# A change to a kernel

A Trainium2 kernel in raw Bass. Each change is traced through the code before it is run; then its result is given, and at the end why.

## The inputs

From the reference program:

~~~python
kernel_name = 'mk_conv_preact_d1_conv_nchw256_988218'
_drawn_inputs = setup_inputs
def setup_inputs(seed: int = 0):
    np.random.seed(seed)
    _w = jnp.asarray
    def _rec_inputs():
        import jax
        import jax.numpy as jnp
        _gk = jax.random.key(seed)
        x = -0.000125 + 0.9999 * jax.random.normal(jax.random.fold_in(_gk, 1), (8, 256, 128, 128), jnp.float32)
        return x
    x = _rec_inputs()
    def _L0_conv_setup():
        import jax, jax.numpy as jnp
        import numpy as np
        B, C, H, W = (8, 256, 128, 128)
        HEADS = 16
        HEADC = C // HEADS
        EPS = 1e-05
        def _layernorm(x, w, b):
            mean = jnp.mean(x, axis=-1, keepdims=True)
            std = jnp.std(x, axis=-1, keepdims=True, ddof=1)
            return (x - mean) / (std + EPS) * w + b
        key = jax.random.key(seed)
        k1, k2 = jax.random.split(key)
        x = jax.random.normal(k1, (B, C, H, W), dtype=jnp.float32)
        w_qkv = jax.random.normal(k2, (3 * C, C), dtype=jnp.float32) * (1.0 / np.sqrt(C))
        b_qkv = jnp.zeros((3 * C,), dtype=jnp.float32)
        kln_w = jnp.ones((HEADS, HEADC), dtype=jnp.float32)
        kln_b = jnp.zeros((HEADS, HEADC), dtype=jnp.float32)
        vln_w = jnp.ones((HEADS, HEADC), dtype=jnp.float32)
        vln_b = jnp.zeros((HEADS, HEADC), dtype=jnp.float32)
        return {'x': x, 'w_qkv': w_qkv, 'b_qkv': b_qkv, 'kln_w': kln_w, 'kln_b': kln_b, 'vln_w': vln_w, 'vln_b': vln_b}
    _L0_conv_all = _L0_conv_setup()
    _L0_conv_in = {k: v for k, v in _L0_conv_all.items() if k in ('w_qkv', 'b_qkv', 'kln_w', 'kln_b', 'vln_w', 'vln_b', )}
    del _L0_conv_all
    return {
        "x": x,
        "L0_conv_w_qkv": _L0_conv_in["w_qkv"],
        "L0_conv_b_qkv": _L0_conv_in["b_qkv"],
        "L0_conv_kln_w": _L0_conv_in["kln_w"],
        "L0_conv_kln_b": _L0_conv_in["kln_b"],
        "L0_conv_vln_w": _L0_conv_in["vln_w"],
        "L0_conv_vln_b": _L0_conv_in["vln_b"],
    }
def setup_inputs(seed=0):
    import zlib
    import numpy as np
    out = dict(_drawn_inputs(seed))
    spreads = {'L0_conv_b_qkv': (0.0, 0.1),
     'L0_conv_kln_w': (1.0, 0.2),
     'L0_conv_kln_b': (0.0, 0.1),
     'L0_conv_vln_w': (1.0, 0.2),
     'L0_conv_vln_b': (0.0, 0.1)}
    factors = {}
    for name, (base, spread) in spreads.items():
        noise = np.random.default_rng([zlib.crc32(name.encode()), seed]).standard_normal(out[name].shape)
        drawn = base * np.exp(spread * noise) if base else spread * noise
        out[name] = jnp.asarray(drawn.astype(out[name].dtype))
    for name, factor in factors.items():
        out[name] = (out[name] * factor).astype(out[name].dtype)
    return out
~~~

## The kernel

This version passes the check below.

~~~python
from contextlib import ExitStack
import concourse.bass as bass
from concourse import mybir
B, C, H, W = 8, 256, 128, 128
N = H * W
HEADS, D = 16, 16
J = D - 1
P = 128
HALVES = C // P
NG = 32
GROUP = C // NG
PAIR = 2 * 3 * D
PAIRS = HEADS // 2
GN_EPS, LN_EPS = 1e-5, 1e-5
KV = 2 * HEADS * J
TILE = 128
GT = 2
STEP = TILE * GT
UNIT = 2 * STEP
SLOT = 2 * UNIT
ISTEPS = N // STEP
IUNITS = N // UNIT
STEPS = B * ISTEPS
PACK = 32
LAG = 5
SHIFT = ISTEPS + LAG
ACC = 2
BATCH = 4
SINGLY = ISTEPS - BATCH
RING = 72
FREE = 8
KVS = 5
SIGS = 3
XAS = 3
XSS = 2
OUTS = 2
LAST_OUTS = STEPS - ISTEPS
STATS_OVER = 53
AGGR = STATS_OVER
MEAN = AGGR + 3
FOLD = 10
Y_SCALE = 64.0
W_SCALE = 1024.0
M_SCALE = 2048.0
TINY = 1e-30
C_MASK, C_AVG, C_KEPT = 0, 128, 256
C_HEL, C_QG, C_EG, C_QL, C_EL = 256, 316, 348, 380, 508
C_WIDTH = 636
fp32 = mybir.dt.float32
fp16 = mybir.dt.float16
ALU = mybir.AluOpType
ACT = mybir.ActivationFunctionType
AX = mybir.AxisListType
RMAX = bass.bass_isa.ReduceOp.max
def build(nc, x, w_qkv, b_qkv, kln_w, kln_b, vln_w, vln_b, consts, out):
    x_v = x.rearrange("b (a p) h w -> b p a (h w)", p=P)
    out_v = out.rearrange("b (a p) h w -> b p a (h w)", p=P)
    ctx = ExitStack()
    with ctx:
        def sb(name, shape, dt):
            return ctx.enter_context(nc.sbuf_tensor(name, shape, dt))
        def sem(name):
            return ctx.enter_context(nc.semaphore(name))
        ring = sb("ring", [P, RING, 2, HALVES, STEP], fp16)
        xa = sb("xa", [P, XAS, HALVES, UNIT], fp32)
        xs = sb("xs", [P, XSS, UNIT], fp32)
        o_sb = sb("o_sb", [P, OUTS, UNIT], fp32)
        kv = sb("kv", [P, KVS, GT, 2 * HEADS, D], fp32)
        sq = sb("sq", [P, GT * KV], fp32)
        sigma = sb("sigma", [P, SIGS, GT, 2 * HEADS], fp32)
        sig_kv = sb("sig_kv", [P, SIGS, GT, HEADS], fp32)
        w_hi = sb("w_hi", [P, HALVES, KV], fp16)
        w_lo = sb("w_lo", [P, HALVES, KV], fp16)
        bias = sb("bias", [P, KV], fp32)
        eps_h = sb("eps_h", [P, 2 * HEADS], fp32)
        tab = sb("tab", [P, C_KEPT], fp32)
        ident = sb("ident", [P, P], fp32)
        g_mat = sb("g_mat", [P, 2, C + 1], fp32)
        l_mat = sb("l_mat", [P, 2, P], fp32)
        l_sc = sb("l_sc", [P, 2, P], fp32)
        s_mat = sb("s_mat", [P, 2, P], fp32)
        u_mat = sb("u_mat", [P, 2, C + 1], fp32)
        m_hi = sb("m_hi", [P, 2, HALVES, P], fp16)
        m_lo = sb("m_lo", [P, 2, HALVES, P], fp16)
        stats = sb("stats", [P, HALVES, N // UNIT, 6], fp32)
        chan = sb("chan", [P, HALVES, 2], fp32)
        dev = sb("dev", [P, HALVES], fp32)
        dev2 = sb("dev2", [P, HALVES], fp32)
        gn_eps = sb("gn_eps", [P, 1], fp32)
        gl_max = sb("gl_max", [P, 4], fp32)
        gl_scale = sb("gl_scale", [P, 4], fp32)
        gl_inv = sb("gl_inv", [P, 4], fp32)
        row_scale = sb("row_scale", [P, 2], fp32)
        gmean = sb("gmean", [P, 2, HALVES], fp32)
        x_scale = sb("x_scale", [P, 2, HALVES], fp32)
        y_scale = sb("y_scale", [P, 2, HALVES], fp32)
        y_shift = sb("y_shift", [P, 2, HALVES], fp32)
        total = sb("total", [P, 2, HALVES], fp32)
        out_scale = sb("out_scale", [P, 2, HALVES], fp32)
        shift = sb("shift", [P, 2, HALVES], fp32)
        inv_total = sb("inv_total", [P, HALVES], fp32)
        f_row = sb("f_row", [P, HALVES], fp32)
        d_row = sb("d_row", [P, HALVES], fp32)
        words = ring[:, :, :, :, :].rearrange("p s l a t -> p (s l a t)").bitcast(fp32)
        room = words[:, 0:FREE * 2 * STEP]
        at = [0]
        def setup_room(rows, width):
            at[0] += width
            assert at[0] <= FREE * 2 * STEP
            return room[0:rows, at[0] - width:at[0]]
        tab2 = setup_room(P, C_WIDTH - C_KEPT)
        wt = setup_room(PAIR, PAIRS * (C + 1)).rearrange("p (t n) -> p t n", t=PAIRS)
        ones = setup_room(1, P)
        brow = setup_room(1, KV)
        klw = setup_room(PAIR, PAIRS)
        klb = setup_room(PAIR, PAIRS)
        lk = setup_room(PAIR, PAIRS * 32).rearrange("p (t n) -> p t n", t=PAIRS)
        vlw = setup_room(P, C)
        vlb = setup_room(P, C)
        wmax = setup_room(P, 3 * 32).rearrange("p (a n) -> p a n", a=3)
        amax = setup_room(P, 32)
        alpha = setup_room(P, 32)
        w0 = C_WIDTH - C_KEPT
        ws = room[:, w0:w0 + 3 * KV].rearrange("p (i n) -> p i n", i=3)
        lk2 = kv[0:PAIR, 0, :, :, :].rearrange("p a h j -> p (a h j)")[:, 0:PAIRS * 32]\
            .rearrange("p (t n) -> p t n", t=PAIRS)
        l_mat2 = kv[:, 1, :, :, :].rearrange("p a h j -> p (a h j)")[:, 0:2 * P].rearrange("p (g c) -> p g c", g=2)
        prod = ctx.enter_context(nc.psum_tensor("prod", [P, 4, 512], fp32))
        blend = ctx.enter_context(nc.psum_tensor("blend", [P, 2, 512], fp32))
        acc = ctx.enter_context(nc.psum_tensor("acc", [P, 512], fp32))
        small = ctx.enter_context(nc.psum_tensor("small", [P, 512], fp32))
        hel = tab2[0:PAIR, C_HEL - C_KEPT:C_HEL - C_KEPT + 60].rearrange("p (v x) -> p v x", v=2)
        avg = tab[:, C_AVG:C_AVG + P]
        mask = tab[:, C_MASK:C_MASK + P]
        consts_in = sem("consts_in")
        setup_cleared = sem("setup_cleared")
        setup_ident = sem("setup_ident")
        setup_lkw = sem("setup_lkw")
        setup_lkb = sem("setup_lkb")
        setup_lw = sem("setup_lw")
        setup_lb = sem("setup_lb")
        setup_l = sem("setup_l")
        setup_copied = sem("setup_copied")
        setup_alpha = sem("setup_alpha")
        setup_ws = sem("setup_ws")
        setup_hi = sem("setup_hi")
        setup_lo = sem("setup_lo")
        setup_inv = sem("setup_inv")
        setup_w = sem("setup_w")
        setup_g = sem("setup_g")
        setup_lk = sem("setup_lk")
        setup_amax = sem("setup_amax")
        setup_wmax = sem("setup_wmax")
        setup_brow = sem("setup_brow")
        setup_rows = sem("setup_rows")
        setup_scale = sem("setup_scale")
        act_setup = sem("act_setup")
        first_in = [sem(f"first_in{i}") for i in range(N // SLOT)]
        xa_in = [sem(f"xa_in{i}") for i in range(XAS)]
        xs_in = [sem(f"xs_in{i}") for i in range(XSS)]
        stored = [sem(f"stored{i}") for i in range(OUTS + XSS)]
        stats_done = sem("stats_done")
        chan_ready = sem("chan_ready")
        group_sum = sem("group_sum")
        std_ready = sem("std_ready")
        scale_ready = sem("scale_ready")
        normed = sem("normed")
        hi_ready = sem("hi_ready")
        split_ready = sem("split_ready")
        projected = sem("projected")
        biased = sem("biased")
        squared = sem("squared")
        summed = sem("summed")
        sigma_ready = sem("sigma_ready")
        pool_sig = sem("pool_sig")
        sig_kv_ready = sem("sig_kv_ready")
        inv_ready = sem("inv_ready")
        v_scaled = sem("v_scaled")
        kv_done = sem("kv_done")
        fold_ready = sem("fold_ready")
        fold_prod = sem("fold_prod")
        folded = sem("folded")
        s_ready = sem("s_ready")
        u_prod = sem("u_prod")
        u_ready = sem("u_ready")
        m_prod = sem("m_prod")
        m_ready = sem("m_ready")
        shift_prod = sem("shift_prod")
        shift_ready = sem("shift_ready")
        mixed = sem("mixed")
        evacuated = sem("evacuated")
        dve_step = sem("dve_step")
        block = ctx.enter_context(nc.Block())
        def first_slot(i):
            at = (FREE + 4 * i) * 2 * STEP
            return words[:, at:at + HALVES * SLOT].rearrange("p (a t) -> p a t", a=HALVES)
        def unit_x(v):
            if v < IUNITS:
                return first_slot(v // 2)[:, :, (v % 2) * UNIT:(v % 2 + 1) * UNIT]
            return xa[:, v % XAS, :, :]
        def step_x(s):
            return unit_x(s // 2)[:, :, (s % 2) * STEP:(s % 2 + 1) * STEP]
        def y_hi(s):
            return ring[:, s % RING, 0, :, :]
        def y_lo(s):
            return ring[:, s % RING, 1, :, :]
        def loads_of(v):
            return v // XAS - (IUNITS + (v - IUNITS) % XAS) // XAS + 1
        def out_place(k):
            if k < LAST_OUTS:
                return k % OUTS, k // OUTS
            i = (k - LAST_OUTS) % (OUTS + XSS)
            return i, (k - LAST_OUTS) // (OUTS + XSS) + (LAST_OUTS // OUTS if i < OUTS else 0)
        def out_at(k):
            i = out_place(k)[0]
            return o_sb[:, i, :] if i < OUTS else xs[:, i - OUTS, :]
        def batches(n):
            return n if n <= SINGLY else SINGLY + (n - SINGLY + BATCH - 1) // BATCH
        def chunks(j):
            n = 2 * IUNITS
            return range(n * min(j, STATS_OVER) // STATS_OVER, n * min(j + 1, STATS_OVER) // STATS_OVER)
        @block.sync
        def _(sp):
            for i in range(N // SLOT):
                if i == 4:
                    sp.wait_ge(consts_in, 16 * 10)
                sp.dma_start(first_slot(i), x_v[0, :, :, i * SLOT:(i + 1) * SLOT]).then_inc(first_in[i], 16)
            def load_unit(v):
                if v - XAS >= IUNITS:
                    sp.wait_ge(split_ready, 2 * (v - XAS) + 2)
                b, u = v // IUNITS, v % IUNITS
                sp.dma_start(xa[:, v % XAS, :, :], x_v[b, :, :, u * UNIT:(u + 1) * UNIT])\
                  .then_inc(xa_in[v % XAS], 16)
            def load_chunk(b, c):
                n = (b - 1) * 2 * IUNITS + c
                if n >= XSS:
                    sp.wait_ge(stats_done, 2 * IUNITS + n - XSS + 1)
                sp.dma_start(xs[:, n % XSS, :], x_v[b, :, c % 2, c // 2 * UNIT:(c // 2 + 1) * UNIT])\
                  .then_inc(xs_in[n % XSS], 16)
            def store(k):
                b, u, half = k // ISTEPS, k % ISTEPS // 2, k % 2
                sp.wait_ge(evacuated, k + 1)
                sp.dma_start(out_v[b, :, half, u * UNIT:(u + 1) * UNIT], out_at(k))\
                  .then_inc(stored[out_place(k)[0]], 16)
            for c in range(XSS):
                load_chunk(1, c)
            for s in range(STEPS + SHIFT):
                v = (s + 6) // 2
                if s % 2 == 0 and IUNITS <= v < B * IUNITS:
                    load_unit(v)
                b, j = (s + 1) // ISTEPS, (s + 1) % ISTEPS
                if b + 1 < B:
                    for c in chunks(j):
                        if b > 0 or c >= XSS:
                            load_chunk(b + 1, c)
                if s >= SHIFT:
                    store(s - SHIFT)
            for k in range(STEPS - OUTS - XSS, STEPS):
                i, before = out_place(k)
                sp.wait_ge(stored[i], 16 * (before + 1))
        @block.gpsimd
        def _(pool):
            nc.gpsimd.memset(ones, 1.0)
            nc.gpsimd.memset(klw, 0.0)
            nc.gpsimd.memset(klb, 0.0).then_inc(setup_cleared, 1)
            nc.gpsimd.memset(ident[:, :], 1.0).then_inc(setup_cleared, 1)
            pool.wait_ge(setup_cleared, 2)
            nc.gpsimd.affine_select(ident[:, :], ident[:, :], [[-1, P]], ALU.is_equal, 0.0, base=0,
                                    channel_multiplier=1).then_inc(setup_ident, 1)
            pool.wait_ge(consts_in, 16 * 10)
            qg = tab2[0:PAIR, C_QG - C_KEPT:C_QG - C_KEPT + 32]
            eg = tab2[0:PAIR, C_EG - C_KEPT:C_EG - C_KEPT + 32]
            wide = [PAIR, PAIRS, 32]
            nc.gpsimd.tensor_tensor(lk, qg[:, None, :].to_broadcast(wide), klw[:, :, None].to_broadcast(wide),
                                    ALU.mult).then_inc(setup_lkw, 1)
            nc.gpsimd.tensor_tensor(lk2, eg[:, None, :].to_broadcast(wide), klb[:, :, None].to_broadcast(wide),
                                    ALU.mult).then_inc(setup_lkb, 1)
            pool.wait_ge(setup_lkw, 1)
            pool.wait_ge(setup_lkb, 1)
            nc.gpsimd.tensor_tensor(lk, lk, lk2, ALU.add).then_inc(setup_lk, 1)
            ql = tab2[:, C_QL - C_KEPT:C_QL - C_KEPT + P]
            el = tab2[:, C_EL - C_KEPT:C_EL - C_KEPT + P]
            wide = [P, 2, P]
            nc.gpsimd.tensor_tensor(l_mat[:, :, :], ql[:, None, :].to_broadcast(wide),
                                    vlw.rearrange("p (g c) -> p g c", g=2), ALU.mult).then_inc(setup_lw, 1)
            nc.gpsimd.tensor_tensor(l_mat2, el[:, None, :].to_broadcast(wide),
                                    vlb.rearrange("p (g c) -> p g c", g=2), ALU.mult).then_inc(setup_lb, 1)
            pool.wait_ge(setup_lw, 1)
            pool.wait_ge(setup_lb, 1)
            nc.gpsimd.tensor_tensor(l_mat[:, :, :], l_mat[:, :, :], l_mat2, ALU.add).then_inc(setup_l, 1)
            pool.wait_ge(setup_wmax, 1)
            nc.gpsimd.partition_all_reduce(amax, wmax[:, 0, :], P, RMAX).then_inc(setup_amax, 1)
            pool.wait_ge(setup_alpha, 1)
            pool.wait_ge(setup_copied, 3)
            for i in range(3):
                w = ws[:, i, :].rearrange("p (h j) -> p h j", j=J)
                nc.gpsimd.tensor_tensor(w, w, alpha[:, :, None].to_broadcast([P, 2 * HEADS, J]),
                                        ALU.mult).then_inc(setup_ws, 1)
            for a in range(HALVES):
                pool.wait_ge(setup_hi, a + 1)
                nc.gpsimd.tensor_tensor(w_lo[:, a, :], ws[:, a, :], w_hi[:, a, :], ALU.subtract).then_inc(setup_lo, 1)
            def low(s):
                pool.wait_ge(hi_ready, s + 1)
                nc.gpsimd.tensor_tensor(y_lo(s), step_x(s), y_hi(s), ALU.subtract).then_inc(split_ready, 1)
            def sigmas(s):
                pool.wait_ge(sigma_ready, s + 1)
                i = s % KVS
                nc.gpsimd.tensor_tensor(kv[:, i, :, :, J], sigma[:, s % SIGS, :, :],
                                        eps_h[:, None, :].to_broadcast([P, GT, 2 * HEADS]),
                                        ALU.add).then_inc(pool_sig, 1)
                pool.wait_ge(pool_sig, s + 1)
                nc.gpsimd.tensor_tensor(sig_kv[:, s % SIGS, :, :], kv[:, i, :, 0:HEADS, J],
                                        kv[:, i, :, HEADS:, J], ALU.mult).then_inc(sig_kv_ready, 1)
            def scale_v(s):
                pool.wait_ge(inv_ready, s + 1)
                i = s % KVS
                v = kv[:, i, :, HEADS:, :]
                nc.gpsimd.tensor_tensor(v, v, sig_kv[:, s % SIGS, :, :, None].to_broadcast([P, GT, HEADS, D]),
                                        ALU.mult).then_inc(v_scaled, 1)
            low(0)
            low(1)
            for w in range(STEPS + 1):
                if w >= 1:
                    sigmas(w - 1)
                if w + 2 < STEPS:
                    low(w + 2)
                if w >= 1:
                    scale_v(w - 1)
        @block.scalar
        def _(act):
            act.dma_start(tab[:, :], consts[:, 0:C_KEPT]).then_inc(consts_in, 16)
            act.dma_start(tab2, consts[:, C_KEPT:]).then_inc(consts_in, 16)
            with nc.allow_non_contiguous_dma(reason="small parameters"):
                act.dma_start(wt[:, :, 0:C], w_qkv.rearrange("(t p) c -> p t c", p=PAIR)).then_inc(consts_in, 16)
                act.dma_start(wt[:, :, C:C + 1], b_qkv.rearrange("(t p one) -> p t one", p=PAIR, one=1)).then_inc(consts_in, 16)
                act.dma_start(vlw, vln_w.rearrange("(one h) d -> one (h d)", one=1).to_broadcast([P, C])).then_inc(consts_in, 16)
                act.dma_start(vlb, vln_b.rearrange("(one h) d -> one (h d)", one=1).to_broadcast([P, C])).then_inc(consts_in, 16)
                act.wait_ge(setup_cleared, 1)
                for row in range(2):
                    q0 = row * 3 * D
                    act.dma_start(klw[q0:q0 + D, :], kln_w.rearrange("(t r) d -> r d t", r=2)[row]).then_inc(consts_in, 16)
                    act.dma_start(klb[q0:q0 + D, :], kln_b.rearrange("(t r) d -> r d t", r=2)[row]).then_inc(consts_in, 16)
            act.wait_ge(setup_w, 1)
            nc.scalar.activation(brow, prod[0:1, 2, 0:KV], ACT.Copy).then_inc(setup_brow, 1)
            act.wait_ge(setup_g, 1)
            nc.scalar.activation(g_mat[:, 0, :], blend[:, 0, 0:C + 1], ACT.Copy).then_inc(act_setup, 1)
            nc.scalar.activation(g_mat[:, 1, :], blend[:, 1, 0:C + 1], ACT.Copy).then_inc(act_setup, 1)
            nc.scalar.activation(ws[:, 0, :], prod[:, 0, 0:KV], ACT.Copy).then_inc(setup_copied, 1)
            nc.scalar.activation(ws[:, 1, :], prod[:, 1, 0:KV], ACT.Copy).then_inc(setup_copied, 1)
            act.wait_ge(setup_w, 2)
            nc.scalar.activation(ws[:, 2, :], prod[:, 3, 0:KV], ACT.Copy).then_inc(setup_copied, 1)
            act.wait_ge(setup_ws, 3)
            for a in range(HALVES):
                nc.scalar.activation(w_hi[:, a, :], ws[:, a, :], ACT.Copy).then_inc(setup_hi, 1)
            nc.scalar.activation(bias[:, :], ws[:, 2, :], ACT.Copy, scale=Y_SCALE).then_inc(setup_hi, 1)
            def group_std(b):
                act.wait_ge(group_sum, 2 * b + 2)
                nc.scalar.activation(x_scale[:, b % 2, :], small[:, 0:HALVES], ACT.Sqrt,
                                     scale=1.0 / Y_SCALE ** 2, bias=gn_eps[:, 0:1]).then_inc(std_ready, 1)
            def normalise(v, a):
                b = v // IUNITS
                if v % IUNITS == 0 and a == 0:
                    act.wait_ge(scale_ready, b + 1)
                if v >= IUNITS:
                    act.wait_ge(xa_in[v % XAS], 16 * loads_of(v))
                t = unit_x(v)[:, a, :]
                nc.scalar.activation(t, t, ACT.Identity, scale=y_scale[:, b % 2, a:a + 1],
                                     bias=y_shift[:, b % 2, a:a + 1]).then_inc(normed, 1)
            def high(s):
                act.wait_ge(normed, 2 * (s // 2) + 2)
                if FREE <= s < RING:
                    act.wait_ge(split_ready, s - FREE + 4)
                if s >= RING:
                    act.wait_ge(mixed, (s - RING) // 2 * 2 + 2)
                nc.scalar.activation(y_hi(s), step_x(s), ACT.Copy).then_inc(hi_ready, 1)
            def squares(s):
                act.wait_ge(biased, s + 1)
                if s >= 1:
                    act.wait_ge(summed, s)
                nc.scalar.activation(sq[:, :].rearrange("p (t h j) -> p t h j", t=GT, j=J),
                                     kv[:, s % KVS, :, :, 0:J], ACT.Square).then_inc(squared, 1)
            def roots(s):
                act.wait_ge(summed, s + 1)
                t = sigma[:, s % SIGS, :, :]
                nc.scalar.activation(t, t, ACT.Sqrt, scale=1.0 / (D - 1)).then_inc(sigma_ready, 1)
            def evacuate(k):
                b, half = k // ISTEPS, k % 2
                if k % ISTEPS == 0:
                    act.wait_ge(shift_ready, b + 1)
                if k == LAST_OUTS:
                    act.wait_ge(stats_done, 2 * IUNITS * B)
                i, before = out_place(k)
                if before:
                    act.wait_ge(stored[i], 16 * before)
                act.wait_ge(mixed, k + 1)
                nc.scalar.activation(out_at(k), blend[:, half, :], ACT.Identity,
                                     scale=out_scale[:, b % 2, half:half + 1],
                                     bias=shift[:, b % 2, half:half + 1]).then_inc(evacuated, 1)
            def copy_u(b):
                act.wait_ge(u_prod, b + 1)
                nc.scalar.activation(u_mat[:, :, 0:C], small[:, :].rearrange("p (g c) -> p g c", g=2),
                                     ACT.Copy).then_inc(u_ready, 1)
                nc.scalar.activation(u_mat[:, :, C:C + 1], acc[:, 2 * P:2 * P + 2].rearrange("p (g c) -> p g c", g=2),
                                     ACT.Copy).then_inc(u_ready, 1)
            group_std(0)
            normalise(0, 0)
            high(0)
            high(1)
            normalise(1, 0)
            normalise(1, 1)
            high(2)
            normalise(2, 0)
            for w in range(STEPS + SHIFT - 1):
                b, j = w // ISTEPS, w % ISTEPS
                v, a = ((w + 5) // 2, 0) if w % 2 else ((w + 4) // 2, 1)
                if v < B * IUNITS:
                    normalise(v, a)
                if w < STEPS:
                    squares(w)
                if w + 1 >= SHIFT:
                    evacuate(w + 1 - SHIFT)
                if w + 3 < STEPS:
                    high(w + 3)
                if j == MEAN and b + 1 < B:
                    group_std(b + 1)
                if j == 1 and 1 <= b <= B:
                    copy_u(b - 1)
                if w < STEPS:
                    roots(w)
        @block.vector
        def _(dve):
            count = [0]
            def own(ins):
                count[0] += 1
                ins.then_inc(dve_step, 1)
                dve.wait_ge(dve_step, count[0])
            def first_stats(slots):
                for i in slots:
                    dve.wait_ge(first_in[i], 16)
                    for half in range(HALVES):
                        for h in range(SLOT // UNIT):
                            dve.bn_stats(stats[:, half, 2 * i + h, :],
                                         first_slot(i)[:, half, h * UNIT:(h + 1) * UNIT]).then_inc(stats_done, 1)
            dve.memset(acc[:, :], 0.0)
            dve.memset(gn_eps[:, :], GN_EPS / Y_SCALE ** 2)
            first_stats(range(0, 7))
            dve.wait_ge(setup_copied, 3)
            own(dve.tensor_reduce(wmax, ws.rearrange("p i (h j) -> p i h j", j=J), AX.X, ALU.max,
                                  apply_absolute_value=True))
            own(dve.tensor_tensor(wmax[:, 0, :], wmax[:, 0, :], wmax[:, 1, :], ALU.max))
            dve.tensor_tensor(wmax[:, 0, :], wmax[:, 0, :], wmax[:, 2, :], ALU.max).then_inc(setup_wmax, 1)
            dve.wait_ge(act_setup, 2)
            dve.wait_ge(setup_l, 1)
            own(dve.tensor_reduce(gl_max[:, 0:2], g_mat[:, :, 0:C], AX.X, ALU.max, apply_absolute_value=True))
            dve.tensor_reduce(gl_max[:, 2:4], l_mat[:, :, :], AX.X, ALU.max, apply_absolute_value=True).then_inc(setup_rows, 1)
            dve.wait_ge(setup_amax, 1)
            own(dve.tensor_scalar(amax, amax, TINY, None, ALU.max))
            own(dve.reciprocal(alpha, amax))
            own(dve.tensor_scalar(eps_h[:, :], alpha, LN_EPS * W_SCALE * Y_SCALE, None, ALU.mult))
            dve.tensor_scalar(alpha, alpha, W_SCALE, None, ALU.mult).then_inc(setup_alpha, 1)
            dve.wait_ge(setup_scale, 1)
            own(dve.tensor_scalar(gl_scale[:, :], small[:, 0:4], float(N), TINY, ALU.mult, ALU.max))
            own(dve.reciprocal(gl_inv[:, :], gl_scale[:, :]))
            own(dve.tensor_tensor(row_scale[:, :], gl_scale[:, 0:2], gl_scale[:, 2:4], ALU.mult))
            for g in range(2):
                dve.tensor_scalar(g_mat[:, g, :], g_mat[:, g, :], gl_inv[:, g:g + 1], None, ALU.mult)
                dve.tensor_scalar(l_mat[:, g, :], l_mat[:, g, :], gl_inv[:, 2 + g:3 + g], None, ALU.mult)
            def chunk_stats(b, c):
                n = (b - 1) * 2 * IUNITS + c
                dve.wait_ge(xs_in[n % XSS], 16 * (n // XSS + 1))
                dve.bn_stats(stats[:, c % 2, c // 2, :], xs[:, n % XSS, :]).then_inc(stats_done, 1)
            def channel_stats(b, a):
                if a == 0:
                    dve.wait_ge(stats_done, 2 * IUNITS * (b + 1))
                ins = dve.bn_aggr(chan[:, a, :], stats[:, a, :, :])
                if a == HALVES - 1:
                    ins.then_inc(chan_ready, 1)
            def group_mean(b):
                dve.wait_ge(group_sum, 2 * b + 1)
                own(dve.tensor_copy(gmean[:, b % 2, :], small[:, 0:HALVES]))
                own(dve.tensor_tensor(dev[:, :], chan[:, :, 0], gmean[:, b % 2, :], ALU.subtract))
                own(dve.tensor_tensor(dev2[:, :], dev[:, :], dev[:, :], ALU.mult))
                dve.tensor_tensor(dev[:, :], dev2[:, :], chan[:, :, 1], ALU.add).then_inc(chan_ready, 1)
            def group_scale(b):
                i = b % 2
                dve.wait_ge(std_ready, b + 1)
                own(dve.reciprocal(y_scale[:, i, :], x_scale[:, i, :]))
                dve.scalar_tensor_tensor(y_shift[:, i, :], gmean[:, i, :], -1.0, y_scale[:, i, :],
                                         ALU.mult, ALU.mult).then_inc(scale_ready, 1)
            def fold_rows(b):
                i = b % 2
                own(dve.scalar_tensor_tensor(total[:, i, :], x_scale[:, i, :], Y_SCALE, row_scale[:, :],
                                             ALU.mult, ALU.add))
                own(dve.reciprocal(inv_total[:, :], total[:, i, :]))
                own(dve.tensor_scalar(out_scale[:, i, :], total[:, i, :], 1.0 / (M_SCALE * Y_SCALE), None, ALU.mult))
                own(dve.scalar_tensor_tensor(f_row[:, :], row_scale[:, :], float(N), inv_total[:, :],
                                             ALU.mult, ALU.mult))
                own(dve.scalar_tensor_tensor(d_row[:, :], x_scale[:, i, :], Y_SCALE, inv_total[:, :],
                                             ALU.mult, ALU.mult))
                if b >= 1:
                    dve.wait_ge(shift_prod, b)
                dve.tensor_scalar(s_mat[:, 0, :], ident[:, :], f_row[:, 0:1], None, ALU.mult)
                dve.tensor_scalar(s_mat[:, 1, :], ident[:, :], f_row[:, 1:2], None, ALU.mult).then_inc(fold_ready, 1)
            def fold(b):
                dve.wait_ge(fold_prod, b + 1)
                dve.tensor_tensor(l_sc[:, :, :], l_mat[:, :, :],
                                  small[:, 0:2 * P].rearrange("p (g c) -> p g c", g=2), ALU.mult).then_inc(folded, 1)
            def add_bias(s):
                if s >= KVS:
                    dve.wait_ge(kv_done, batches(s - KVS + 1))
                dve.wait_ge(projected, s + 1)
                dve.tensor_tensor(
                    kv[:, s % KVS, :, :, 0:J],
                    prod[:, 2 * (s % 2):2 * (s % 2) + 2, 0:KV].rearrange("p t (h j) -> p t h j", j=J),
                    bias[:, :].rearrange("p (h j) -> p h j", j=J)[:, None, :, :].to_broadcast([P, GT, 2 * HEADS, J]),
                    ALU.add).then_inc(biased, 1)
            def sum_squares(s):
                dve.wait_ge(squared, s + 1)
                dve.tensor_reduce(sigma[:, s % SIGS, :, :],
                                  sq[:, :].rearrange("p (t h j) -> p t h j", t=GT, j=J),
                                  AX.X, ALU.add).then_inc(summed, 1)
            def invert(s):
                dve.wait_ge(sig_kv_ready, s + 1)
                dve.reciprocal(sig_kv[:, s % SIGS, :, :], sig_kv[:, s % SIGS, :, :]).then_inc(inv_ready, 1)
            def read_sums(b):
                dve.wait_ge(kv_done, batches(ISTEPS * (b + 1)))
                dve.tensor_tensor(s_mat[:, :, :], acc[:, 0:2 * P].rearrange("p (g c) -> p g c", g=2),
                                  mask[:, None, :].to_broadcast([P, 2, P]), ALU.mult).then_inc(s_ready, 1)
            def split_m(b):
                dve.wait_ge(m_prod, b + 1)
                for g in range(2):
                    part = small[:, g * (C + P):g * (C + P) + P]
                    own(dve.scalar_tensor_tensor(part, ident[:, :], d_row[:, g:g + 1], part, ALU.mult, ALU.add))
                if b >= 1:
                    dve.wait_ge(mixed, ISTEPS * b)
                hi = m_hi[:, :, :, :].rearrange("p g a c -> p (g a c)")
                lo = m_lo[:, :, :, :].rearrange("p g a c -> p (g a c)")
                own(dve.tensor_scalar(hi, small[:, :], M_SCALE, None, ALU.mult))
                dve.scalar_tensor_tensor(lo, small[:, :], M_SCALE, hi, ALU.mult, ALU.subtract).then_inc(m_ready, 1)
            def out_shift(b):
                i = b % 2
                dve.wait_ge(shift_prod, b + 1)
                own(dve.tensor_tensor(shift[:, i, :], acc[:, 2 * P + 2:2 * P + 4], total[:, i, :], ALU.mult))
                dve.tensor_tensor(shift[:, i, :], shift[:, i, :], gmean[:, i, :], ALU.add).then_inc(shift_ready, 1)
            first_stats(range(7, N // SLOT))
            for a in range(HALVES):
                channel_stats(0, a)
            group_mean(0)
            group_scale(0)
            dve.wait_ge(scale_ready, 1)
            first_half = unit_x(0)[:, 1, :]
            dve.tensor_scalar(first_half, first_half, gmean[:, 0, 1:2], y_scale[:, 0, 1:2],
                              ALU.subtract, ALU.mult).then_inc(normed, 1)
            for w in range(STEPS + 4):
                b, j = w // ISTEPS, w % ISTEPS
                if w < STEPS:
                    add_bias(w)
                if 1 <= w <= STEPS:
                    invert(w - 1)
                if j == 1 and b >= 1:
                    read_sums(b - 1)
                if j == 3 and b >= 1:
                    split_m(b - 1)
                if b + 1 < B:
                    for c in chunks(j):
                        chunk_stats(b + 1, c)
                    if AGGR <= j < AGGR + HALVES:
                        channel_stats(b + 1, j - AGGR)
                    if j == MEAN - 1:
                        group_mean(b + 1)
                    if j == MEAN + 1:
                        group_scale(b + 1)
                if j == FOLD and b < B:
                    fold_rows(b)
                if j == FOLD + 2 and b < B:
                    fold(b)
                if w < STEPS:
                    sum_squares(w)
                if j == 2 and b >= 1:
                    out_shift(b - 1)
        @block.tensor
        def _(pe):
            pe.wait_ge(consts_in, 16 * 10)
            pe.wait_ge(setup_lk, 1)
            for t in range(PAIRS):
                for a in range(HALVES):
                    o = prod[:, a, 0:KV].rearrange("p (v x) -> p v x", v=2)[:, :, 30 * t:30 * t + 30]
                    pe.matmul(o, wt[:, t, a * P:(a + 1) * P], hel, start=True, stop=True)
                o = prod[0:1, 2, 0:KV].rearrange("p (v x) -> p v x", v=2)[:, :, 30 * t:30 * t + 30]
                ins = pe.matmul(o, wt[:, t, C:C + 1], hel, start=True, stop=True)
            ins.then_inc(setup_w, 1)
            for t in range(PAIRS):
                r = 32 * (t % 4)
                ins = pe.matmul(blend[r:r + 32, t // 4, 0:C + 1], lk[:, t, :], wt[:, t, :], start=True, stop=True)
            ins.then_inc(setup_g, 1)
            pe.wait_ge(setup_brow, 1)
            pe.matmul(prod[:, 3, 0:KV], ones, brow, start=True, stop=True).then_inc(setup_w, 1)
            pe.wait_ge(setup_rows, 1)
            pe.matmul(small[:, 0:4], mask, gl_max[:, :], start=True, stop=True).then_inc(setup_scale, 1)
            pe.wait_ge(setup_ident, 1)
            pe.wait_ge(setup_hi, 3)
            pe.wait_ge(setup_lo, 2)
            def mean_over_group(b):
                pe.wait_ge(chan_ready, 2 * b + 1)
                pe.matmul(small[:, 0:HALVES], avg, chan[:, :, 0], start=True, stop=True).then_inc(group_sum, 1)
            def square_over_group(b):
                pe.wait_ge(chan_ready, 2 * b + 2)
                pe.matmul(small[:, 0:HALVES], avg, dev[:, :], start=True, stop=True).then_inc(group_sum, 1)
            def project(s, t):
                if t == 0:
                    pe.wait_ge(split_ready, s + 1)
                    if s >= 2:
                        pe.wait_ge(biased, s - 1)
                o = prod[:, 2 * (s % 2) + t, 0:KV]
                tok = slice(t * TILE, (t + 1) * TILE)
                for a in range(HALVES):
                    hi, lo = y_hi(s)[:, a, tok], y_lo(s)[:, a, tok]
                    pe.matmul(o, hi, w_hi[:, a, :], start=a == 0, stop=False)
                    pe.matmul(o, hi, w_lo[:, a, :], start=False, stop=False)
                    ins = pe.matmul(o, lo, w_hi[:, a, :], start=False, stop=a == HALVES - 1)
                if t == GT - 1:
                    ins.then_inc(projected, 1)
            def accumulate(first, count):
                pe.wait_ge(v_scaled, first + count)
                if first % ISTEPS == 0 and first > 0:
                    pe.wait_ge(s_ready, first // ISTEPS)
                    pe.wait_ge(shift_ready, first // ISTEPS)
                for s in range(first, first + count):
                    i = s % KVS
                    for t in range(GT):
                        for g in range(2):
                            for r in range(0, P, PACK):
                                h = 8 * g + r // D
                                ins = pe.matmul(acc[r:r + PACK, g * P + r:g * P + r + PACK],
                                                kv[:, i, t, h:h + PACK // D, :],
                                                kv[:, i, t, HEADS + h:HEADS + h + PACK // D, :],
                                                start=s % ISTEPS == 0 and t == 0 and g == 0,
                                                stop=s % ISTEPS == ISTEPS - 1 and t == GT - 1,
                                                skip_group_check=True)
                ins.then_inc(kv_done, 1)
            def mix(k):
                b, u, half = k // ISTEPS, k // 2, k % 2
                if k % ISTEPS == 0:
                    pe.wait_ge(m_ready, b + 1)
                if k >= 2:
                    pe.wait_ge(evacuated, k - 1)
                r = 2 * u % RING
                for a in range(HALVES):
                    hi, lo = ring[:, r:r + 2, 0, a, :], ring[:, r:r + 2, 1, a, :]
                    pe.matmul(blend[:, half, :], m_hi[:, half, a, :], hi, start=a == 0, stop=False)
                    pe.matmul(blend[:, half, :], m_hi[:, half, a, :], lo, start=False, stop=False)
                    ins = pe.matmul(blend[:, half, :], m_lo[:, half, a, :], hi, start=False,
                                    stop=a == HALVES - 1)
                ins.then_inc(mixed, 1)
            def spread_rows(b):
                pe.wait_ge(fold_ready, b + 1)
                for g in range(2):
                    ins = pe.matmul(small[:, g * P:(g + 1) * P], mask, s_mat[:, g, :], start=True, stop=True)
                ins.then_inc(fold_prod, 1)
            def multiply_u(b):
                pe.wait_ge(s_ready, b + 1)
                for g in range(2):
                    pe.matmul(small[:, g * C:(g + 1) * C], s_mat[:, g, :], g_mat[:, g, 0:C], start=True, stop=True)
                for g in range(2):
                    ins = pe.matmul(acc[:, 2 * P + g:2 * P + g + 1], s_mat[:, g, :], g_mat[:, g, C:C + 1],
                                    start=True, stop=True, skip_group_check=True)
                ins.then_inc(u_prod, 1)
            def multiply_m(b):
                pe.wait_ge(u_ready, 2 * (b + 1))
                pe.wait_ge(folded, b + 1)
                for g in range(2):
                    for a in range(HALVES):
                        o = small[:, g * C + a * P:g * C + (a + 1) * P]
                        ins = pe.matmul(o, u_mat[:, g, a * P:(a + 1) * P], l_sc[:, g, :], start=True, stop=True)
                ins.then_inc(m_prod, 1)
            def multiply_shift(b):
                for g in range(2):
                    ins = pe.matmul(acc[:, 2 * P + 2 + g:2 * P + 3 + g], l_sc[:, g, :], u_mat[:, g, C:C + 1],
                                    start=True, stop=True, skip_group_check=True)
                ins.then_inc(shift_prod, 1)
            def unread(count):
                for _ in range(count):
                    pe.matmul(blend[:, 0, 0:KV], w_hi[:, 0, 0:P], w_hi[:, 1, :], start=True, stop=True)
            pe.wait_ge(stats_done, 48)
            unread(24)
            mean_over_group(0)
            square_over_group(0)
            unread(16)
            for s in range(STEPS + SHIFT):
                b, j = s // ISTEPS, s % ISTEPS
                if s >= SHIFT:
                    mix(s - SHIFT)
                if b + 1 < B and j == MEAN:
                    mean_over_group(b + 1)
                if b + 1 < B and j == MEAN + 1:
                    square_over_group(b + 1)
                if b < B and j == FOLD + 2:
                    spread_rows(b)
                if 1 <= b <= B and j == 3:
                    multiply_m(b - 1)
                    multiply_shift(b - 1)
                if ACC < s <= SINGLY + ACC:
                    accumulate(s - ACC - 1, 1)
                if s < STEPS:
                    project(s, 0)
                if 1 <= b <= B and j == 2:
                    multiply_u(b - 1)
                if s < STEPS:
                    project(s, 1)
                if SINGLY + ACC < s < STEPS + ACC and (s - ACC) % BATCH == BATCH - 1:
                    accumulate(s - ACC - BATCH + 1, BATCH)
def _tables():
    import numpy as np
    q = np.zeros((D, J))
    for j in range(J):
        q[:j + 1, j] = 1.0 / np.sqrt((j + 1) * (j + 2))
        q[j + 1, j] = -(j + 1) / np.sqrt((j + 1) * (j + 2))
    t = np.zeros((P, C_WIDTH))
    for h in range(2):
        for kind in range(2):
            r = 48 * h + 16 * (1 + kind)
            t[r:r + D, C_HEL + 30 * kind + J * h:C_HEL + 30 * kind + J * (h + 1)] = q
        t[48 * h:48 * h + D, C_QG + 16 * h:C_QG + 16 * h + J] = q
        t[48 * h:48 * h + D, C_EG + 16 * h + J] = 1.0
    for h in range(8):
        s = slice(16 * h, 16 * h + 16)
        t[16 * h:16 * h + J, C_QL + 16 * h:C_QL + 16 * h + 16] = q.T
        t[16 * h + J, C_EL + 16 * h:C_EL + 16 * h + 16] = 1.0
        t[s, C_MASK + 16 * h:C_MASK + 16 * h + 16] = 1.0 / N
    for g in range(P // GROUP):
        t[GROUP * g:GROUP * (g + 1), C_AVG + GROUP * g:C_AVG + GROUP * (g + 1)] = 1.0 / GROUP
    return t.astype(np.float32)
_INS = ["x", "L0_conv_w_qkv", "L0_conv_b_qkv", "L0_conv_kln_w", "L0_conv_kln_b", "L0_conv_vln_w", "L0_conv_vln_b"]
def kernel(**inputs):
    import numpy as _np
    import concourse.bacc as _bacc
    from concourse import mybir as _mybir
    from concourse.bass_utils import run_bass_kernel_spmd as _run
    nc = _bacc.Bacc("TRN2", target_bir_lowering=False, num_devices=1)
    arrays, args = {}, []
    for name in _INS:
        a = _np.ascontiguousarray(inputs[name])
        arrays[f"in_{name}"] = a
        args.append(nc.dram_tensor(f"in_{name}", a.shape, _mybir.dt.from_np(a.dtype), kind="ExternalInput").ap())
    tables = _tables()
    arrays["in_tables"] = tables
    args.append(nc.dram_tensor("in_tables", tables.shape, fp32, kind="ExternalInput").ap())
    args.append(nc.dram_tensor("out_0", (B, C, H, W), fp32, kind="ExternalOutput").ap())
    build(nc, *args)
    r = _run(nc, [arrays], core_ids=[0])
    return r.results[0]["out_0"]
~~~

## The check

Each version is built for the chip and then run in the instruction-level simulator with its race detector on. The run must end, and the outputs must be finite and agree with the reference within bounds. A version can fail by a data race, a semaphore race, a deadlock, NaN or inf, wrong values, a read of memory that it has not written, or a refusal by the build. The simulator fills memory that was never written with NaN and refuses most reads of bytes that still belong to an earlier tile.

## Change 1, to the kernel above

~~~diff
--- before.py
+++ after.py
@@ -110,7 +110,7 @@
             return room[0:rows, at[0] - width:at[0]]
         tab2 = setup_room(P, C_WIDTH - C_KEPT)
         wt = setup_room(PAIR, PAIRS * (C + 1)).rearrange("p (t n) -> p t n", t=PAIRS)
-        ones = setup_room(1, P)
+        ones = setup_room(32, P)
         brow = setup_room(1, KV)
         klw = setup_room(PAIR, PAIRS)
         klb = setup_room(PAIR, PAIRS)
@@ -118,10 +118,13 @@
         vlw = setup_room(P, C)
         vlb = setup_room(P, C)
         wmax = setup_room(P, 3 * 32).rearrange("p (a n) -> p a n", a=3)
-        amax = setup_room(P, 32)
         alpha = setup_room(P, 32)
         w0 = C_WIDTH - C_KEPT
         ws = room[:, w0:w0 + 3 * KV].rearrange("p (i n) -> p i n", i=3)
+        spare = kv[:, 2, :, :, :].rearrange("p a h j -> p (a h j)")
+        rows = spare[0:PAIRS, 0:3 * PAIR].rearrange("p (i n) -> p i n", i=3)
+        top = spare[0:32, 3 * PAIR:3 * PAIR + 1]
+        spread = spare[0:32, 3 * PAIR + 1:3 * PAIR + 33]
         lk2 = kv[0:PAIR, 0, :, :, :].rearrange("p a h j -> p (a h j)")[:, 0:PAIRS * 32]\
             .rearrange("p (t n) -> p t n", t=PAIRS)
         l_mat2 = kv[:, 1, :, :, :].rearrange("p a h j -> p (a h j)")[:, 0:2 * P].rearrange("p (g c) -> p g c", g=2)
@@ -145,7 +148,10 @@
         setup_ws = sem("setup_ws")
         setup_hi = sem("setup_hi")
         setup_lo = sem("setup_lo")
-        setup_inv = sem("setup_inv")
+        setup_turned = sem("setup_turned")
+        setup_kl = sem("setup_kl")
+        setup_top = sem("setup_top")
+        setup_spread = sem("setup_spread")
         setup_w = sem("setup_w")
         setup_g = sem("setup_g")
         setup_lk = sem("setup_lk")
@@ -222,8 +228,6 @@
         @block.sync
         def _(sp):
             for i in range(N // SLOT):
-                if i == 4:
-                    sp.wait_ge(consts_in, 16 * 10)
                 sp.dma_start(first_slot(i), x_v[0, :, :, i * SLOT:(i + 1) * SLOT]).then_inc(first_in[i], 16)
             def load_unit(v):
                 if v - XAS >= IUNITS:
@@ -261,13 +265,12 @@
         @block.gpsimd
         def _(pool):
             nc.gpsimd.memset(ones, 1.0)
-            nc.gpsimd.memset(klw, 0.0)
-            nc.gpsimd.memset(klb, 0.0).then_inc(setup_cleared, 1)
+            nc.gpsimd.memset(rows, 0.0).then_inc(setup_cleared, 1)
             nc.gpsimd.memset(ident[:, :], 1.0).then_inc(setup_cleared, 1)
             pool.wait_ge(setup_cleared, 2)
             nc.gpsimd.affine_select(ident[:, :], ident[:, :], [[-1, P]], ALU.is_equal, 0.0, base=0,
                                     channel_multiplier=1).then_inc(setup_ident, 1)
-            pool.wait_ge(consts_in, 16 * 10)
+            pool.wait_ge(setup_kl, 3)
             qg = tab2[0:PAIR, C_QG - C_KEPT:C_QG - C_KEPT + 32]
             eg = tab2[0:PAIR, C_EG - C_KEPT:C_EG - C_KEPT + 32]
             wide = [PAIR, PAIRS, 32]
@@ -288,8 +291,6 @@
             pool.wait_ge(setup_lw, 1)
             pool.wait_ge(setup_lb, 1)
             nc.gpsimd.tensor_tensor(l_mat[:, :, :], l_mat[:, :, :], l_mat2, ALU.add).then_inc(setup_l, 1)
-            pool.wait_ge(setup_wmax, 1)
-            nc.gpsimd.partition_all_reduce(amax, wmax[:, 0, :], P, RMAX).then_inc(setup_amax, 1)
             pool.wait_ge(setup_alpha, 1)
             pool.wait_ge(setup_copied, 3)
             for i in range(3):
@@ -332,14 +333,17 @@
             act.dma_start(tab2, consts[:, C_KEPT:]).then_inc(consts_in, 16)
             with nc.allow_non_contiguous_dma(reason="small parameters"):
                 act.dma_start(wt[:, :, 0:C], w_qkv.rearrange("(t p) c -> p t c", p=PAIR)).then_inc(consts_in, 16)
-                act.dma_start(wt[:, :, C:C + 1], b_qkv.rearrange("(t p one) -> p t one", p=PAIR, one=1)).then_inc(consts_in, 16)
                 act.dma_start(vlw, vln_w.rearrange("(one h) d -> one (h d)", one=1).to_broadcast([P, C])).then_inc(consts_in, 16)
                 act.dma_start(vlb, vln_b.rearrange("(one h) d -> one (h d)", one=1).to_broadcast([P, C])).then_inc(consts_in, 16)
                 act.wait_ge(setup_cleared, 1)
-                for row in range(2):
-                    q0 = row * 3 * D
-                    act.dma_start(klw[q0:q0 + D, :], kln_w.rearrange("(t r) d -> r d t", r=2)[row]).then_inc(consts_in, 16)
-                    act.dma_start(klb[q0:q0 + D, :], kln_b.rearrange("(t r) d -> r d t", r=2)[row]).then_inc(consts_in, 16)
+                act.dma_start(rows[:, 0, :], b_qkv.rearrange("(t p) -> t p", p=PAIR)).then_inc(consts_in, 16)
+                for i, kln in ((1, kln_w), (2, kln_b)):
+                    act.dma_start(rows[:, i, :].rearrange("t (r d) -> t r d", r=2)[:, :, 0:D],
+                                  kln.rearrange("(t r) d -> t r d", r=2)).then_inc(consts_in, 16)
+            act.wait_ge(setup_turned, 1)
+            nc.scalar.activation(klw, small[0:PAIR, PAIRS:2 * PAIRS], ACT.Copy).then_inc(setup_kl, 1)
+            nc.scalar.activation(klb, small[0:PAIR, 2 * PAIRS:3 * PAIRS], ACT.Copy).then_inc(setup_kl, 1)
+            nc.scalar.activation(wt[:, :, C], small[0:PAIR, 0:PAIRS], ACT.Copy).then_inc(setup_kl, 1)
             act.wait_ge(setup_w, 1)
             nc.scalar.activation(brow, prod[0:1, 2, 0:KV], ACT.Copy).then_inc(setup_brow, 1)
             act.wait_ge(setup_g, 1)
@@ -443,19 +447,22 @@
                                          first_slot(i)[:, half, h * UNIT:(h + 1) * UNIT]).then_inc(stats_done, 1)
             dve.memset(acc[:, :], 0.0)
             dve.memset(gn_eps[:, :], GN_EPS / Y_SCALE ** 2)
-            first_stats(range(0, 7))
+            first_stats(range(0, 12))
             dve.wait_ge(setup_copied, 3)
             own(dve.tensor_reduce(wmax, ws.rearrange("p i (h j) -> p i h j", j=J), AX.X, ALU.max,
                                   apply_absolute_value=True))
             own(dve.tensor_tensor(wmax[:, 0, :], wmax[:, 0, :], wmax[:, 1, :], ALU.max))
             dve.tensor_tensor(wmax[:, 0, :], wmax[:, 0, :], wmax[:, 2, :], ALU.max).then_inc(setup_wmax, 1)
+            dve.wait_ge(setup_top, 1)
+            own(dve.tensor_reduce(top, small[0:32, 128:128 + P], AX.X, ALU.max))
+            own(dve.tensor_scalar(top, top, TINY, None, ALU.max))
+            dve.tensor_scalar(spread, ident[0:32, 0:32], top, None, ALU.mult).then_inc(setup_spread, 1)
             dve.wait_ge(act_setup, 2)
             dve.wait_ge(setup_l, 1)
             own(dve.tensor_reduce(gl_max[:, 0:2], g_mat[:, :, 0:C], AX.X, ALU.max, apply_absolute_value=True))
             dve.tensor_reduce(gl_max[:, 2:4], l_mat[:, :, :], AX.X, ALU.max, apply_absolute_value=True).then_inc(setup_rows, 1)
             dve.wait_ge(setup_amax, 1)
-            own(dve.tensor_scalar(amax, amax, TINY, None, ALU.max))
-            own(dve.reciprocal(alpha, amax))
+            own(dve.reciprocal(alpha, small[:, 256:256 + 32]))
             own(dve.tensor_scalar(eps_h[:, :], alpha, LN_EPS * W_SCALE * Y_SCALE, None, ALU.mult))
             dve.tensor_scalar(alpha, alpha, W_SCALE, None, ALU.mult).then_inc(setup_alpha, 1)
             dve.wait_ge(setup_scale, 1)
@@ -542,7 +549,7 @@
                 dve.wait_ge(shift_prod, b + 1)
                 own(dve.tensor_tensor(shift[:, i, :], acc[:, 2 * P + 2:2 * P + 4], total[:, i, :], ALU.mult))
                 dve.tensor_tensor(shift[:, i, :], shift[:, i, :], gmean[:, i, :], ALU.add).then_inc(shift_ready, 1)
-            first_stats(range(7, N // SLOT))
+            first_stats(range(12, N // SLOT))
             for a in range(HALVES):
                 channel_stats(0, a)
             group_mean(0)
@@ -580,7 +587,12 @@
                     out_shift(b - 1)
         @block.tensor
         def _(pe):
-            pe.wait_ge(consts_in, 16 * 10)
+            pe.wait_ge(consts_in, 16 * 8)
+            pe.wait_ge(setup_ident, 1)
+            for i in range(3):
+                ins = pe.matmul(small[0:PAIR, i * PAIRS:(i + 1) * PAIRS], rows[:, i, :], ident[0:PAIRS, 0:PAIRS],
+                                start=True, stop=True)
+            ins.then_inc(setup_turned, 1)
             pe.wait_ge(setup_lk, 1)
             for t in range(PAIRS):
                 for a in range(HALVES):
@@ -594,10 +606,13 @@
                 ins = pe.matmul(blend[r:r + 32, t // 4, 0:C + 1], lk[:, t, :], wt[:, t, :], start=True, stop=True)
             ins.then_inc(setup_g, 1)
             pe.wait_ge(setup_brow, 1)
-            pe.matmul(prod[:, 3, 0:KV], ones, brow, start=True, stop=True).then_inc(setup_w, 1)
+            pe.matmul(prod[:, 3, 0:KV], ones[0:1, :], brow, start=True, stop=True).then_inc(setup_w, 1)
+            pe.wait_ge(setup_wmax, 1)
+            pe.matmul(small[0:32, 128:128 + P], wmax[:, 0, :], ident[:, :], start=True, stop=True).then_inc(setup_top, 1)
+            pe.wait_ge(setup_spread, 1)
+            pe.matmul(small[:, 256:256 + 32], ones, spread, start=True, stop=True).then_inc(setup_amax, 1)
             pe.wait_ge(setup_rows, 1)
             pe.matmul(small[:, 0:4], mask, gl_max[:, :], start=True, stop=True).then_inc(setup_scale, 1)
-            pe.wait_ge(setup_ident, 1)
             pe.wait_ge(setup_hi, 3)
             pe.wait_ge(setup_lo, 2)
             def mean_over_group(b):
@@ -681,8 +696,8 @@
             def unread(count):
                 for _ in range(count):
                     pe.matmul(blend[:, 0, 0:KV], w_hi[:, 0, 0:P], w_hi[:, 1, :], start=True, stop=True)
-            pe.wait_ge(stats_done, 48)
-            unread(24)
+            pe.wait_ge(stats_done, 52)
+            unread(20)
             mean_over_group(0)
             square_over_group(0)
             unread(16)
~~~

### Trace

1. The hunks, in order.
 - `ones` grows to `[32, P]`. `amax` leaves `room`. `rows`, `top` and `spread` are views of `kv` slot 2.
 - `setup_inv` goes. `setup_turned`, `setup_kl`, `setup_top` and `setup_spread` arrive.
 - SP loses its `consts_in` wait before load 4.
 - Pool clears `rows` instead of `klw`/`klb`, waits `setup_kl` 3, and loses `partition_all_reduce`.
 - ACT loads `rows` with three DMAs in place of five small ones, then copies `klw`, `klb` and `wt[:, :, C]` out of PSUM `small`.
 - DVE runs 12 slots of statistics first. It then makes `top` and `spread`, and takes `alpha` from `small[:, 256:288]`.
 - PE waits `consts_in` 128, turns `rows` into `small[0:96, 0:24]`, transposes `wmax` into `small[0:32, 128:256]`, and broadcasts `spread` into `small[:, 256:288]`. The late `setup_ident` wait moves up.
 - `stats_done` 48 becomes 52, and `unread(24)` becomes `unread(20)`.

2. Room layout. `tab2` is 380 words, `wt` 2056 (2436), `ones` 128 (2564), `brow` 480 (3044), `klw` and `klb` 16 (3060), `lk` 256 (3316), `vlw` and `vlb` 512 (3828), `wmax` 96 (3924), `alpha` 32 (3956). The limit is 8·512 = 4096, so the assert holds. `ws` spans 380..1820, inside `wt` only, and ACT writes it after `setup_g`, the last read of `wt`.

3. `spare` has 2·32·16 = 1024 words. `rows` takes 0..287, `top` 288, `spread` 289..320. `lk2` and `l_mat2` use slots 0 and 1. The first main-loop writer of slot 2 is `add_bias(2)`, on DVE, after `setup_amax` and `setup_copied`, which follow the PE reads of `spread` and `rows`. Closed.

4. Does the removed SP wait protect bytes? `first_slot(4)` begins at word (8+16)·512 = 12288, and `room` ends at 4096. No overlap; the wait only delayed traffic.

5. DMA counts on `consts_in`: `tab`, `tab2`, `wt`, `vlw`, `vlb`, and three for `rows` make 8, so 128 means all landed. ACT's `setup_cleared` 1 comes from the `rows` memset, the first increment on Pool. Could the `ident` memset supply it? It follows on the same engine, whose queue the Trainium skill calls FIFO. The skill warns that the Q7 cores do not wait for each other between instructions, but completion needs all eight cores, and each core does the `rows` work first. Closed.

6. Values of the turn. `rows[t, 0, p]` = b[96t+p]; the matmul gives `small[p, t]` = `rows[t, 0, p]`, so `wt[p, t, C]` = b[96t+p], as the removed DMA did. For `kln`, `rows[t, i, 48r+d]` = kln[2t+r, d] with the other 64 positions cleared; `klw[48r+d, t]` receives it, matching `q0 = row * 3 * D`. Operands are `[8, 96]` and `[8, 8]`, giving `[96, 8]`; shapes are legal, output in PSUM.

7. Visibility of those copies. PE waits `setup_lk`; Pool makes it after `setup_kl` 3, the third increment being the `wt[:, :, C]` copy. Pool's `tab2`, `vlw` and `vlb` reads are covered by the chain `consts_in` 128, `setup_turned`, `setup_kl`. PE next writes `small` after `setup_wmax`, which follows ACT's `setup_copied` 3, hence after ACT's reads of that bank. Closed.

8. The maximum. `wmax[:, 0, :]` is `[128, 32]`; times `ident` it yields `[32, 128]`. DVE reduces to `top` `[32, 1]`, floors at `TINY`, and forms a diagonal `spread`. `ones` `[32, 128]` transposed times `spread` puts `top[j]` in column j of every partition. `ones` was set by Pool before `setup_ident`, which PE awaited. DVE's read of `ident` follows `setup_top`, after the same wait. Each dependent DVE pair has `own` between. The values equal the old all-reduce.

9. Deadlock? DVE: `setup_copied`, `setup_wmax`, wait `setup_top`, `setup_spread`, wait `act_setup` and `setup_l`, `setup_rows`, wait `setup_amax`. PE: wait `setup_wmax`, `setup_top`, wait `setup_spread`, `setup_amax`, wait `setup_rows`, `setup_scale`. ACT's copies need only `setup_g` and the second `setup_w`, which precede all this. Pool's `setup_l` comes before its `setup_alpha` wait. No cycle.

10. Are accesses to the bank `small` ordered in that exchange? `small` is `[P, 512]` fp32, exactly one 2 KiB bank. The first pair is ordered: PE writes 128:256, DVE reads it after `setup_top`, and PE writes 256:288 after `setup_spread`. The next pair differs. DVE issues
 `dve.tensor_reduce(gl_max[:, 2:4], ...).then_inc(setup_rows, 1)`, then `dve.wait_ge(setup_amax, 1)`, then `own(dve.reciprocal(alpha, small[:, 256:256 + 32]))`.
 PE issues
 `pe.wait_ge(setup_rows, 1)`, then `pe.matmul(small[:, 0:4], mask, gl_max[:, :], start=True, stop=True)`.
 `setup_rows` rises before the reciprocal starts. `setup_amax` comes from the matmul before `setup_rows`, so it is normally met already. From that rise on, DVE's read of columns 256..287 and PE's write of columns 0..3 are both free to go.

11. Does anything order them? PE's next wait after `setup_rows` lies behind the matmul; DVE's next wait on PE is `setup_scale`, after the reciprocal. Neither holds the other back. The bytes are disjoint, and `start=True` clears bits, not data, so the value survives logically. But all 128 partitions of one bank are shared by both. The Trainium skill's PSUM page says a TensorE write and a VectorE read on one bank and quadrant at once raise `PSUM_COLLISION`, at disjoint columns too, with wrong data to readers. The old `amax` lay in SBUF, so this pair is new.

12. Does the earlier code keep such pairs apart by bank? `accumulate` waits `shift_ready` before writing `acc[:, 0:256]`, while `out_shift` reads `acc[:, 258:260]`: disjoint bytes, yet ordered. Main-loop `prod` and `blend` pairs use separate banks. So this is the one unordered bank pair noticed.

13. The statistics. Slots 0..11 give 48 increments, slot 12 reaches 52, and the total stays 64. The `unread` matmuls start after `setup_hi` and `setup_lo`, so the `blend` bank has been read by ACT. Closed.

14. Later reuse of `room` by `high(0)` follows DVE's `normed`, after `setup_scale`, which follows PE's reads of `ones` and `wmax`. Closed.

15. Weighing. Values, counts, shapes and waits close. The fault is the unordered PE write and DVE read in bank `small`, released by the same `setup_rows` moment. The uncertainty is whether the detector judges by bank or by bytes; the named class includes bank conflicts. Forecast: a data race on `small`.

Verdict before the run: it fails with a data race (chance of passing: 20 in 100).

### Result

The version failed with a data race.

~~~text
PsumBankConflict: PSUM bank conflict (core 0): PE WRITE(small) and the earlier DVE READ(small) both use PSUM bank 7, partitions 0-31, and nothing orders them: the earlier instruction is DVE instruction #59 and engine PE is only synchronized with DVE instructions through #58.
Prior Instruction I-13303 : DVE Reciprocal wait:S[setup_amax]>=1 out=[dt.float32@ring_set+3924:[[36864, 128], [1, 32]]] in=[dt.float32@small_set+256:[[512, 128], [1, 32]]]  update:S[dve_step]++1
Current Instruction I-18221 :  PE Matmult wait:S[setup_rows]>=1 out=[dt.float32@small_set:[[512, 128], [1, 4]]] in=[dt.float32@gl_max_set:[[4, 128], [1, 4]], dt.float32@tab_set:[[256, 128], [1, 128]]] start_tensor_calc=True stop_tensor_calc=True tile_size=(128, 128) tile_position=(0, 0)  update:S[setup_scale]++1
~~~

## Trying a fix

Steps 10 and 11 found this: DVE #59 is the `reciprocal` of `small[:, 256:256 + 32]`; `setup_rows` synchronizes PE only through #58 before it writes `small[:, 0:4]` in bank 7. PE must also await `setup_alpha`, the first existing increment after that read completes.

~~~diff
--- before.py
+++ after.py
@@ -613,4 +613,5 @@
             pe.matmul(small[:, 256:256 + 32], ones, spread, start=True, stop=True).then_inc(setup_amax, 1)
             pe.wait_ge(setup_rows, 1)
+            pe.wait_ge(setup_alpha, 1)
             pe.matmul(small[:, 0:4], mask, gl_max[:, :], start=True, stop=True).then_inc(setup_scale, 1)
             pe.wait_ge(setup_hi, 3)
~~~

DVE raises `setup_alpha` only after `own` has awaited the reciprocal, so the bank read precedes the PE write. DVE needs only `setup_amax` for this, which PE raises earlier, and awaits `setup_scale` afterwards, so no cycle forms. `setup_alpha` rises once and Pool's wait does not consume it. The other `small` pairs appear ordered; the remaining risk is a later fault in the new setup that this conflict hid. Chance of passing: 88 in 100.

The patched version passed the check.

The run confirms that the added wait closes the reported conflict and that no other fault shows; the patched version was not run on a chip. It cures the fault, giving up the overlap of this matmul with the reciprocal and the two `tensor_scalar` instructions after it. "the first existing increment after that read completes" is false: the reciprocal itself raises `dve_step`. Moving the `setup_rows` increment behind the reciprocal would be another place.

## Why change 1 failed

The deciding rule, which the check enforces and the Trainium skill's PSUM page states, is that two engines must be ordered per bank and quadrant, not per byte. In the first passing kernel the same matmul was safe because the reciprocal read `amax` in SBUF.

Results on a chip could be wrong: the skill says an overlap raises `PSUM_COLLISION`, and colliding reads mostly get wrong data. Whether the two overlap in time there was not tested.

The trace in hindsight. The forecast of a failure by a data race on `small` was right, and steps 10 and 11 decided it. The result settles step 15's doubt whether the detector judges by bank or by bytes: it judges by bank. The patched version keeps the layout, turn, DMA counts and statistics counts of steps 2 to 9, 13 and 14, and it passed the check.

To carry over. When a value that one engine reads moves from SBUF into a PSUM bank, look for every access by another engine to any column of that bank in the same quadrants, and check that waits order it either before the read or after the read has completed.
